# A change to a kernel

A Trainium2 kernel in raw Bass. Each change is traced through the code before it is run; then its result is given, and at the end why.

## The inputs

From the reference program:

~~~python
kernel_name = 'mk_adaln_ffn_d2_seqx_r8_1f5007'
~~~

The reference program's inputs, by name, type and shape:

~~~text
x: float32 [64, 32, 512]
cond_128: float32 [64, 128]
fside_S_0: float32 [32]
L0_cond_weight: float32 [32, 8, 9]
L0_cond_c_weight: float32 [32, 128]
L0_ffn_weight: float32 [512, 512]
L1_cond_W0: float32 [128, 128]
L1_cond_b0: float32 [128]
L1_cond_W1: float32 [128, 128]
L1_cond_b1: float32 [128]
L1_cond_W2: float32 [128, 8]
L1_cond_b2: float32 [8]
L1_cond_weight: float32 [8, 32, 32, 1]
L1_cond_bias_k: float32 [8, 32]
L1_ffn_kernel: bool [512, 512]
L1_ffn_scale: float32 []
~~~

## The kernel

This version passes the check below. Parts that the changes do not touch are left out, as marked.

~~~python
from contextlib import ExitStack
import concourse.bass as bass
from concourse import mybir
P = 128
F32 = mybir.dt.float32
F32R = mybir.dt.float32r
F16 = mybir.dt.float16
U8 = mybir.dt.uint8
ALU = mybir.AluOpType
ACT = mybir.ActivationFunctionType
AX_X = mybir.AxisListType.X
QMAX = 127.0
HALF_BIAS = 1536.0
ROUND = 1.5 * 2.0 ** 23 + 0x6600
TINY = 1.2e-38
def adaln_ffn(nc, x, cond, fside, conv_w, cond_w, ffn0_w, w0, b0, w1, b1, w2, b2, mix_w, mix_b,
              ffn1_w, ffn1_scale, out):
    B, C, L = x.shape
    D = cond.shape[1]
    _, CG, TAPS = conv_w.shape
    G = C // CG
    NK = w2.shape[1]
    NB = P // C
    NT = B // NB
    LC = L // P
    PAD = TAPS // 2
    SH = 2
    MS = (TAPS + 1) // SH
    CH = C // 2
    GH = G // 2
    NR = P // (CH * SH)
    HL = L // SH
    XW = L + 2 * PAD
# ... lines 34 to 43 stand in the diff
    with ExitStack() as ctx:
        def sb(name, shape, dt=F32):
            return ctx.enter_context(nc.sbuf_tensor(name, shape, dt))
        def sem(name):
            return ctx.enter_context(nc.semaphore(name))
        ident = sb("ident", [P, P])
        ident_h = sb("ident_h", [P, P], F16)
# ... lines 51 to 63 stand in the diff
        bias_col = sb("bias_col", [P, 2, NT])
        cond_raw = sb("cond_raw", [B, D])
        cond_w_raw = sb("cond_w_raw", [C, D])
        cond_T = sb("cond_T", [D, B])
        cond_wT = sb("cond_wT", [D, C, SH])
        q_raw = sb("q_raw", [P, LC, L])
        q_round = sb("q_round", [P, LC, L])
        q_max = sb("q_max", [P, 3, LC])
# ... lines 72 to 78 stand in the diff
        w0_sb = sb("w0_sb", [D, P])
        w1_sb = sb("w1_sb", [P, P])
        w2_sb = sb("w2_sb", [P, NK])
        b0_col = sb("b0_col", [P, 1])
        b1_col = sb("b1_col", [P, 1])
        b2_rows = sb("b2_rows", [B, NK])
        mixk = sb("mixk", [NK, C, C])
        mixb = sb("mixb", [NK, C])
        hid = sb("hid", [P, 2, B])
        att = sb("att", [B, 3, NK])
        att_s = sb("att_s", [B, 4])
        att_T = sb("att_T", [NK, B])
        aggb = sb("aggb", [B, 2, C], F32R)
# ... lines 92 to 98 stand in the diff
        row_both = sb("row_both", [P, 2, 2, 2])
        c_scale = sb("c_scale", [P, 2, 2, 2])
        c_inv = sb("c_inv", [P, 2, 2, 2])
        n_scale = sb("n_scale", [P, 2, 2, 2])
        n_high = sb("n_high", [P, 2, 2])
        a_scale = sb("a_scale", [P, NT])
        rounded = sb("rounded", [P, 4, 2, HL])
        xq = sb("xq", [P, 2, 4 * P], F16)
        xr = sb("xr", [P, 4, L])
        delta = sb("delta", [P, 2, L], F16)
        x1 = sb("x1", [P, NX1, L])
        z = sb("z", [P, 2, L])
        z_hi = sb("z_hi", [P, NH, L], F32R)
# ... lines 112 to 124 stand in the diff
        q_in = [sem(f"q_in{a}") for a in range(LC)]
        sign_in = sem("sign_in"); scale_in = sem("scale_in")
        w0_in = sem("w0_in"); b0_in = sem("b0_in"); w1_in = sem("w1_in"); b1_in = sem("b1_in")
        w2_in = sem("w2_in"); b2_in = sem("b2_in"); mixk_in = sem("mixk_in"); mixb_in = sem("mixb_in")
        cond_turned = sem("cond_turned"); cond_copied = sem("cond_copied")
        spread_ready = sem("spread_ready"); conv_turned = sem("conv_turned"); conv_copied = sem("conv_copied")
        ctx_ready = sem("ctx_ready"); fside_copied = sem("fside_copied"); bias_copied = sem("bias_copied")
        h_mm = sem("h_mm"); h_ready = sem("h_ready")
        logits_mm = sem("logits_mm"); soft_step = sem("soft_step"); exp_ready = sem("exp_ready")
        att_ready = sem("att_ready"); att_turned = sem("att_turned"); att_copied = sem("att_copied")
        aggb_mm = sem("aggb_mm"); aggb_hi = sem("aggb_hi"); aggb_lo = sem("aggb_lo"); aggb_rows = sem("aggb_rows")
# ... lines 136 to 146 stand in the diff
        xq_ready = sem("xq_ready"); ffn0_done = sem("ffn0_done"); delta_ready = sem("delta_ready")
        x1_ready = sem("x1_ready"); mix_done = sem("mix_done"); z_ready = sem("z_ready")
        hi_ready = sem("hi_ready"); lo_ready = sem("lo_ready"); ffn1_done = sem("ffn1_done")
        res_ready = sem("res_ready")
        def need(eng, s, value):
# ... lines 152 to 158 stand in the diff
            return FIN[C * ol:C * (ol + 1), :].rearrange("p (o t b) -> p b t o", o=OH, b=NB)[:, b]
        block = ctx.enter_context(nc.Block())
# ... lines 161 to 171 stand in the diff
            def store(t):
                sp.wait_ge(res_ready, t + 1)
                sp.dma_start(out_rows[P * t:P * (t + 1), :], res[:, t % 4, :]).then_inc(stored[t % 4], 16)
            sp.wait_ge(pad_zeroed, 1)
            sp.dma_start(conv_pad[:, :, 1:1 + TAPS], conv_w).then_inc(conv_in, 16)
# ... lines 177 to 206 stand in the diff
        def _(pe):
            def warm(n):
# ... lines 209 to 215 stand in the diff
                pe.wait_ge(h_ready, 1)
                pe.wait_ge(w1_in, 16)
                pe.matmul(SMALL[:, B:2 * B], w1_sb[:], hid[:, 0, :], start=True, stop=True).then_inc(h_mm, 1)
            def logits():
                pe.wait_ge(h_ready, 2)
                pe.wait_ge(w2_in, 16)
                pe.matmul(SMALL[0:B, 2 * B:2 * B + NK], hid[:, 1, :], w2_sb[:], start=True, stop=True)\
                  .then_inc(logits_mm, 1)
            def ffn0_weights(a):
                pe.wait_ge(q_rounded, a + 1)
                need(pe, wq_ready, a - 1)
                for ih in range(2):
                    for p in range(2):
                        first = 4 * P * ih + 2 * p
                        mm = pe.transpose(QTURN[a % 2].bitcast(F16)[:, P * (2 * ih + p):P * (2 * ih + p + 1)],
# ... lines 231 to 239 stand in the diff
                pe.transpose(SMALL[0:NK, 3 * B:4 * B], att[:, 2, :], ident[0:B, 0:B]).then_inc(att_turned, 1)
            def mixing_weights():
                pe.wait_ge(att_copied, 1)
# ... lines 243 to 249 stand in the diff
                                   start=True, stop=True)
                mm.then_inc(agg_mm, 1)
            def spread_bias(n, last_turn):
                pe.wait_ge(aggb_rows, 32)
# ... lines 254 to 282 stand in the diff
                if t in (4, 5, 6):
                    pe.wait_ge(bc_copied, t - 2)
                for g in range(2):
                    for ih in range(2):
                        first = 2 * P * ih
                        turned = TURN[:, 2 * P * ih:2 * P * (ih + 1)].rearrange("i (p j g o) -> i g p j o", p=SH, j=NB, g=2)
                        mm = pe.matmul(turned[:, g], rounded[:, t % 4, g, :].bitcast(F16)[:, first:first + 2 * P:2],
                                       ident_p[:], start=True, stop=True)
                mm.then_inc(turn_done, 1)
            def ffn0_tile(t):
                pe.wait_ge(xq_ready, t + 1)
                need(pe, delta_ready, t)
                for c in range(LC):
                    mm = pe.matmul(ACC, xq[:, t % 2, P * c:P * (c + 1)], wq[:, c, :], start=(c == 0), stop=(c == LC - 1))
                mm.then_inc(ffn0_done, 1)
            def mix_tile(t):
                pe.wait_ge(x1_ready, t + 1)
                need(pe, z_ready, t)
                for c in range(LC):
                    mm = pe.matmul(Z[:, P * c:P * (c + 1)], x1[:, t % NX1, P * c:P * (c + 1)], mix[:, t, :],
                                   start=True, stop=True)
                mm.then_inc(mix_done, 1)
            def ffn1_tile(t):
                pe.wait_ge(hi_ready, t + 1)
                need(pe, res_ready, t)
                for c in range(LC):
                    pe.matmul(FIN, z_hi[:, t % NH, P * c:P * (c + 1)], sign[:, c, :], start=(c == 0), stop=False)
                pe.wait_ge(lo_ready, t + 1)
                for c in range(LC):
                    mm = pe.matmul(FIN, z_lo[:, t % NH, P * c:P * (c + 1)], sign[:, c, :], start=False,
                                   stop=(c == LC - 1))
# ... lines 314 to 374 stand in the diff
                    ffn1_tile(t - 5)
                if t in (5, 6, 7):
                    spread_bias(t - 4, t - 2)
                if 2 <= t - 2 < NT:
                    ffn0_tile(t - 2)
                if 1 <= t - 3 < NT:
                    mix_tile(t - 3)
# ... lines 382 to 424 stand in the diff
            def softmax_first():
                dve.wait_ge(logits_mm, 1)
                dve.wait_ge(b2_in, 16)
                dve.tensor_tensor(att[:, 0, :], SMALL[0:B, 2 * B:2 * B + NK], b2_rows[:], ALU.add).then_inc(soft_step, 1)
                dve.wait_ge(soft_step, 1)
                dve.tensor_reduce(att_s[:, 0:1], att[:, 0, :], AX_X, ALU.max).then_inc(soft_step, 1)
                dve.wait_ge(soft_step, 2)
                dve.tensor_scalar(att_s[:, 1:2], att_s[:, 0:1], -1.0, None, ALU.mult).then_inc(soft_step, 1)
            def softmax_second():
                dve.wait_ge(exp_ready, 1)
                dve.reciprocal(att_s[:, 3:4], att_s[:, 2:3]).then_inc(soft_step, 1)
                dve.wait_ge(soft_step, 4)
                dve.tensor_scalar(att[:, 2, :], att[:, 1, :], att_s[:, 3:4], None, ALU.mult).then_inc(att_ready, 1)
            def attention_copy():
                dve.wait_ge(att_turned, 1)
                dve.tensor_copy(att_T[:], SMALL[0:NK, 3 * B:4 * B]).then_inc(att_copied, 1)
            def mixed_bias():
# ... lines 442 to 444 left out
                dve.tensor_tensor(aggb[:, 1, :], SMALL[0:B, 4 * B:4 * B + C], aggb[:, 0, :].bitcast(F32), ALU.subtract)\
                   .then_inc(aggb_lo, 1)
            def mixing_weights():
                dve.wait_ge(mix_zeroed, 1)
                dve.wait_ge(agg_mm, 1)
                for b in range(NB):
                    last = dve.tensor_copy(mix_block(b, OL - 1), agg_block(b, OL - 1))
# ... lines 452 to 458 stand in the diff
            def scales(t, n):
                q, hs = t // 2 % 2, slice(t % 2, t % 2 + n)
                flat = lambda a: a[:, q, hs, :].rearrange("r h g -> r (h g)")
                done = t + n
                dve.wait_ge(max_done, done)
                dve.stream_shuffle(flat(row_swap), flat(row_max), [i ^ 1 for i in range(32)]).then_inc(swap_done, n)
                dve.wait_ge(swap_done, done)
                dve.scalar_tensor_tensor(out=flat(row_both), in0=flat(row_max), scalar=QMAX * TINY, in1=flat(row_swap),
                                         op0=ALU.max, op1=ALU.max).then_inc(both_done, n)
                dve.wait_ge(both_done, done)
                dve.tensor_scalar(flat(c_scale), flat(row_both), 1.0 / QMAX, None, ALU.mult).then_inc(cscale_done, n)
                dve.wait_ge(cscale_done, done)
                dve.reciprocal(flat(c_inv), flat(c_scale)).then_inc(cinv_done, n)
                dve.stream_shuffle(flat(n_scale), flat(c_scale), [2 * (i % 16) for i in range(32)]).then_inc(nscale_done, n)
                dve.wait_ge(nscale_done, done)
                dve.tensor_scalar(n_high[:, q, hs], n_scale[:, q, hs, 1], low_high[:, 1:2], None, ALU.mult)\
                   .then_inc(nhigh_done, n)
# ... lines 476 to 489 stand in the diff
                need(dve, x1_ready, t - 1)
                dve.scalar_tensor_tensor(out=delta[:, t % 2, :], in0=ACC, scalar=a_scale[:, t:t + 1],
                                         in1=w_scale[:], op0=ALU.mult, op1=ALU.mult).then_inc(delta_ready, 1)
            def mix_bias(t):
                dve.wait_ge(mix_done, t + 1)
                dve.wait_ge(bc_copied, t // 4 + 1)
                need(dve, hi_ready, t - 1)
                need(dve, lo_ready, t - 1)
                dve.tensor_tensor(z[:, t % 2, :].rearrange("p (c r) -> p c r", c=LC),
                                  Z.rearrange("p (c r) -> p c r", c=LC),
                                  aggb_bc[:, t:t + 1, :].to_broadcast([P, LC, P]), ALU.add).then_inc(z_ready, 1)
            def result(t):
                dve.wait_ge(ffn1_done, t + 1)
                need(dve, stored[t % 4], 16 * (t // 4))
# ... lines 504 to 571 stand in the diff
                act.activation(hid[:, n, :], SMALL[:, B * n:B * (n + 1)], ACT.Gelu, bias=bias).then_inc(h_ready, 1)
            def ffn0_weights(a):
                act.wait_ge(q_turned, a + 1)
                act.activation(wq[:, :, P * a:P * (a + 1)],
                               QTURN[a % 2].bitcast(F16)[:, 0:L].rearrange("p (c f) -> p c f", c=LC),
                               ACT.Identity, bias=half_col[:, 0:1]).then_inc(wq_ready, 1)
            def exponentials():
                act.wait_ge(soft_step, 3)
                act.activation(att[:, 1, :], att[:, 0, :], ACT.Exp, bias=att_s[:, 1:2],
                               accum_out=att_s[:, 2:3]).then_inc(exp_ready, 1)
            def mixing_weights():
                act.wait_ge(mix_zeroed, 1)
                act.wait_ge(agg_mm, 1)
                for ol in range(OL - 1):
                    for b in range(NB):
                        last = act.activation(mix_block(b, ol), agg_block(b, ol), ACT.Copy)
                last.then_inc(agg_copied, 1)
            def spread_bias(n):
# ... lines 590 to 603 stand in the diff
                act.activation(xq[:, t % 2, :], TURN, ACT.Identity, bias=half_col[:, 0:1])\
                   .then_inc(xq_ready, 1)
            def high_part(t):
# ... lines 607 to 640 stand in the diff
            pool.wait_ge(ident_part, 1)
            nc.gpsimd.affine_select(out=ident[:], in_=ident[:], compare_op=ALU.not_equal, fill=1.0, base=0,
                                    pattern=[[-1, P]], channel_multiplier=1).then_inc(ident_ready, 1)
            nc.gpsimd.memset(group_mask[:], 1.0).then_inc(mask_part, 1)
            pool.wait_ge(mask_part, 1)
            nc.gpsimd.affine_select(out=group_mask[:], in_=group_mask[:], compare_op=ALU.is_ge, fill=0.0, base=0,
                                    pattern=[[-CG, G]], channel_multiplier=1).then_inc(mask_part, 1)
            pool.wait_ge(mask_part, 2)
# ... lines 649 to 660 stand in the diff
              .then_inc(ident_h_ready, 1)
            nc.gpsimd.memset(row_mask[:], 1.0).then_inc(rowm_part, 1)
            pool.wait_ge(rowm_part, 1)
            nc.gpsimd.affine_select(out=row_mask[:], in_=row_mask[:], compare_op=ALU.is_ge, fill=0.0, base=0,
                                    pattern=[[-CH, 2 * NR]], channel_multiplier=1).then_inc(rowm_part, 1)
# ... lines 666 to 678 stand in the diff
                need(pool, res_ready, t - NX1 + 1)
                nc.gpsimd.tensor_tensor(x1[:, t % NX1, :], xr[:, t % 4, :], delta[:, t % 2, :], ALU.add)\
                  .then_inc(x1_ready, 1)
            def low_part(t):
                pool.wait_ge(hi_ready, t + 1)
# ... lines 684 to 697 stand in the diff
def kernel(**inputs):
    import numpy as _np
# ... lines 700 to 716 left out
~~~

## The check

Each version is built for the chip and then run in the instruction-level simulator with its race detector on. The run must end, and the outputs must be finite and agree with the reference within bounds. A version can fail by a data race, a semaphore race, a deadlock, NaN or inf, wrong values, a read of memory that it has not written, or a refusal by the build. The simulator fills memory that was never written with NaN and refuses most reads of bytes that still belong to an earlier tile.

## Change 1, to the kernel above

~~~diff
--- before.py
+++ after.py
@@ -34,10 +34,10 @@
     OL = P // C
     OH = C // OL
     NQ = B * C // 512
-    NX = 3
+    NX = 2
     NX1 = 6
     NH = 3
-    WARM = (9, 3, 3)
+    WARM = (7, 3)
     assert D == P and CH * SH == C and NR == 4 and MS * SH == TAPS + 1 and NT == 16 and NQ == 4
     x_rows = x.rearrange("b c l -> (b c) l")
     out_rows = out.rearrange("b c l -> (b c) l")
@@ -51,13 +51,14 @@
         ones = sb("ones", [P, P])
         ones_r = sb("ones_r", [2, P], F32R)
         half_col = sb("half_col", [P, 1])
+        table_col = sb("table_col", [P, 2])
         group_mask = sb("group_mask", [C, G])
-        in_half = sb("in_half", [C, GH])
+        fold = sb("fold", [C, CH])
         row_mask = sb("row_mask", [P, 2 * NR])
         low_high = sb("low_high", [P, 2])
         ident_p = sb("ident_p", [P, P], F16)
         conv_pad = sb("conv_pad", [C, CG, TAPS + 3])
-        conv_spread = sb("conv_spread", [C, SH, MS, GH, CG, SH])
+        conv_spread = sb("conv_spread", [C, SH, MS, G, CG, SH])
         conv_st = sb("conv_st", [P, MS, CH, SH])
         fside_row = sb("fside_row", [1, C])
         fside_rep = sb("fside_rep", [1, C, SH])
@@ -72,7 +73,6 @@
         q_inv = sb("q_inv", [P, LC])
         wq = sb("wq", [P, LC, L], F16)
         w_scale = sb("w_scale", [P, L])
-        w_diag = sb("w_diag", [P, LC, P])
         sign_raw = sb("sign_raw", [P, LC, L], U8)
         sign = sb("sign", [P, LC, L], F32R)
         scale_col = sb("scale_col", [P, 1])
@@ -92,7 +92,7 @@
         aggb_row = sb("aggb_row", [2, B * C], F32R)
         aggb_bc = sb("aggb_bc", [P, NT, P])
         mix = sb("mix", [P, NT, P])
-        xs = sb("xs", [P, NX, NB, XW])
+        xs = sb("xs", [P, NX, 2, NB, XW])
         ysb = sb("ysb", [P, 4, 2, HL])
         row_max = sb("row_max", [P, 2, 2, 2])
         row_swap = sb("row_swap", [P, 2, 2, 2])
@@ -112,13 +112,13 @@
         z_lo = sb("z_lo", [P, NH, L], F32R)
         res = sb("res", [P, 4, L])
         ps = ctx.enter_context(nc.psum_tensor("ps", [P, 8, 512], F32))
-        Y = [ps[:, r, 0:HL] for r in range(NR)]
+        Y = [ps[:, r, :] for r in range(NR)]
         TURN, ACC, Z, FIN = ps[:, 4, :], ps[:, 5, :], ps[:, 6, :], ps[:, 7, :]
         SMALL = Z
-        QTURN = [ACC, FIN]
+        QTURN = [ACC, TURN]
         warm_set = sem("warm_set"); pads_set = sem("pads_set"); consts_set = sem("consts_set")
         ident_part = sem("ident_part"); ident_ready = sem("ident_ready"); ident_h_ready = sem("ident_h_ready")
-        mask_part = sem("mask_part"); mask_ready = sem("mask_ready"); half_ready = sem("half_ready")
+        mask_part = sem("mask_part"); mask_ready = sem("mask_ready"); fold_ready = sem("fold_ready"); gelu_table = sem("gelu_table")
         rowm_part = sem("rowm_part"); rowm_ready = sem("rowm_ready"); low_high_ready = sem("low_high_ready")
         mix_zeroed = sem("mix_zeroed"); sign_ready = sem("sign_ready"); pad_zeroed = sem("pad_zeroed")
         cond_in = sem("cond_in"); cond_w_in = sem("cond_w_in"); conv_in = sem("conv_in"); fside_in = sem("fside_in")
@@ -136,11 +136,11 @@
         agg_mm = sem("agg_mm"); agg_copied = sem("agg_copied"); bc_mm = sem("bc_mm"); bc_copied = sem("bc_copied")
         q_maxima = sem("q_maxima"); q_scales = sem("q_scales"); q_floored = sem("q_floored")
         q_inverted = sem("q_inverted"); q_rounded = sem("q_rounded"); q_turned = sem("q_turned")
-        wq_ready = sem("wq_ready"); diag_ready = sem("diag_ready"); wsc_mm = sem("wsc_mm"); wsc_ready = sem("wsc_ready")
-        x_in = [[sem(f"x_in{s}{h}") for h in range(2)] for s in range(NX)]
+        wq_ready = sem("wq_ready"); wsc_mm = sem("wsc_mm"); wsc_ready = sem("wsc_ready")
+        x_in = [[sem(f"x_in{s}{q}") for q in range(2)] for s in range(NX)]
         xr_in = [sem(f"xr_in{s}") for s in range(4)]
         stored = [sem(f"stored{s}") for s in range(4)]
-        conv_done = sem("conv_done"); y_ready = sem("y_ready"); max_done = sem("max_done")
+        pair_done = sem("pair_done"); conv_done = sem("conv_done"); y_ready = sem("y_ready"); max_done = sem("max_done")
         swap_done = sem("swap_done"); both_done = sem("both_done"); cscale_done = sem("cscale_done")
         cinv_done = sem("cinv_done"); nscale_done = sem("nscale_done"); nhigh_done = sem("nhigh_done")
         ascale_done = sem("ascale_done"); quant_done = sem("quant_done"); turn_done = sem("turn_done")
@@ -152,7 +152,7 @@
             if value > 0:
                 eng.wait_ge(s, value)
         def slot(t):
-            return (t // 2) % NX
+            return t // 4 % NX
         def mix_block(b, ol):
             return mix[C * b:C * (b + 1), :, C * b + ol:C * (b + 1):OL]
         def agg_block(b, ol):
@@ -161,11 +161,13 @@
         @block.sync
         def _(sp):
             def load_x(t):
-                need(sp, conv_done, t - 2 * NX + 1)
-                h = t % 2
+                if t // 4 == NX:
+                    sp.wait_ge(pair_done, 2)
+                need(sp, conv_done, t // 4 - NX)
+                q, h = t // 2 % 2, t % 2
                 for s in range(SH):
-                    sp.dma_start(xs[64 * h + s:64 * (h + 1):SH, slot(t), :, PAD - s:PAD - s + L],
-                                 x[NB * t:NB * (t + 1)].rearrange("b c l -> c b l")).then_inc(x_in[slot(t)][h], 16)
+                    sp.dma_start(xs[64 * h + s:64 * (h + 1):SH, slot(t), q, :, PAD - s:PAD - s + L],
+                                 x[NB * t:NB * (t + 1)].rearrange("b c l -> c b l")).then_inc(x_in[slot(t)][q], 16)
             def load_rows(t):
                 need(sp, x1_ready, t - 3)
                 sp.dma_start(xr[:, t % 4, :], x_rows[P * t:P * (t + 1), :]).then_inc(xr_in[t % 4], 16)
@@ -177,30 +179,27 @@
             sp.wait_ge(pads_set, 2)
             load_x(0)
             load_x(1)
-            sp.dma_start(mixk[:], mix_w).then_inc(mixk_in, 16)
-            sp.dma_start(mixb[:], mix_b).then_inc(mixb_in, 16)
+            for a in range(LC):
+                sp.dma_start(q_raw[:, a, :], ffn0_w[P * a:P * (a + 1), :]).then_inc(q_in[a], 16)
+            load_x(2)
+            load_x(3)
             load_rows(0)
             sp.dma_start(sign_raw[:], ffn1_w.rearrange("(a p) f -> p a f", p=P)).then_inc(sign_in, 16)
-            load_x(2)
-            load_x(3)
-            sp.dma_start(scale_col[:], ffn1_scale.partition_broadcast(P)).then_inc(scale_in, 16)
             load_rows(1)
             load_x(4)
             load_x(5)
+            load_x(6)
+            load_x(7)
             load_rows(2)
             load_rows(3)
-            sp.wait_ge(aggb_lo, 1)
-            for h in range(2):
-                sp.dma_start(aggb_row[h:h + 1, :].bitcast(F32).rearrange("a (b o) -> a b o", b=B),
-                             aggb[:, h, :].bitcast(F32)).then_inc(aggb_rows, 16)
-            for t in range(2, NT + 6):
-                if t % 2 == 0 and t + 4 < NT:
+            sp.dma_start(scale_col[:], ffn1_scale.partition_broadcast(P)).then_inc(scale_in, 16)
+            for t in range(4, NT + 5):
+                if t + 4 < NT:
                     load_x(t + 4)
-                    load_x(t + 5)
-                if 4 <= t + 1 < NT:
-                    load_rows(t + 1)
-                if 0 <= t - 6 < NT:
-                    store(t - 6)
+                if t < NT:
+                    load_rows(t)
+                if 0 <= t - 5 < NT:
+                    store(t - 5)
             for s in range(4):
                 sp.wait_ge(stored[s], 16 * (NT // 4))
         @block.tensor
@@ -209,7 +208,6 @@
                 for _ in range(n):
                     pe.matmul(ACC[:, 0:P], ones[:], ones[:], start=True, stop=True)
             def hidden1():
-                pe.wait_ge(bias_copied, 1)
                 pe.wait_ge(w0_in, 16)
                 pe.matmul(SMALL[:, 0:B], w0_sb[:], cond_T[:, 0:B], start=True, stop=True).then_inc(h_mm, 1)
             def hidden2():
@@ -231,9 +229,10 @@
                                           q_round[:, a, :].bitcast(F16)[:, first:first + 4 * P - 3:4], ident_h[:])
                 mm.then_inc(q_turned, 1)
             def ffn0_scales():
-                pe.wait_ge(diag_ready, LC)
+                pe.wait_ge(wq_ready, LC)
                 for a in range(LC):
-                    mm = pe.matmul(TURN[:, P * a:P * (a + 1)], ones[:], w_diag[:, a, :], start=True, stop=True)
+                    mm = pe.matmul(TURN[:, P * a:P * (a + 1)], q_max[:, 1, a:a + 1].to_broadcast([P, P]), ident[:],
+                                   start=True, stop=True)
                 mm.then_inc(wsc_mm, 1)
             def attention():
                 pe.wait_ge(att_ready, 1)
@@ -243,7 +242,6 @@
                 pe.wait_ge(mixk_in, 16)
                 pe.wait_ge(mixb_in, 16)
                 pe.matmul(SMALL[0:B, 4 * B:4 * B + C], att_T[:], mixb[:], start=True, stop=True).then_inc(aggb_mm, 1)
-                pe.wait_ge(wq_ready, LC)
                 for h in range(OH):
                     mm = pe.matmul(FIN[:, B * h:B * (h + 1)],
                                    mixk[:, OL * h:OL * (h + 1), :].rearrange("k o c -> k (o c)"), att_T[:],
@@ -254,29 +252,23 @@
                 pe.wait_ge(consts_set, 2)
                 need(pe, xq_ready, last_turn + 1)
                 pe.matmul(TURN, ones_r[:], aggb_row[:, 512 * n:512 * (n + 1)], start=True, stop=True).then_inc(bc_mm, 1)
-            def conv_inputs(t):
-                pe.wait_ge(x_in[slot(t)][t % 2], 32 * (t // (2 * NX) + 1))
-                need(pe, y_ready, t - 1)
-            def conv_step(t, m):
-                h = t % 2
-                for r in (2 * h, 2 * h + 1):
+            def conv_inputs(n, qs):
+                for q in qs:
+                    pe.wait_ge(x_in[n % NX][q], 64 * (n // NX + 1))
+                need(pe, y_ready, 2 * (4 * n + 2 * qs[0]))
+            def conv_step(n, qs, m):
+                for r in range(NR):
                     for j in range(NB):
-                        mm = pe.matmul(Y[r][C * j:C * (j + 1), :],
+                        mm = pe.matmul(Y[r][C * j:C * (j + 1), HL * qs[0]:HL * (qs[-1] + 1)],
                                        conv_st[C * r:C * (r + 1), m].rearrange("k o p -> k (o p)"),
-                                       xs[C * r:C * (r + 1), slot(t), j, SH * m:SH * m + L - 1:SH],
+                                       xs[C * r:C * (r + 1), n % NX, qs[0]:qs[-1] + 1, j, SH * m:SH * m + L - 1:SH],
                                        start=(m == 0), stop=(m == MS - 1), tile_position=(C * r, C * j))
-                if m == MS - 1:
-                    mm.then_inc(conv_done, 1)
-            def conv_tile(t):
-                conv_inputs(t)
+                return mm
+            def conv(n, qs):
+                conv_inputs(n, qs)
                 for m in range(MS):
-                    conv_step(t, m)
-            def conv_pair(t):
-                conv_inputs(t)
-                conv_inputs(t + 1)
-                for m in range(MS):
-                    conv_step(t, m)
-                    conv_step(t + 1, m)
+                    mm = conv_step(n, qs, m)
+                mm.then_inc(pair_done if n == 0 else conv_done, 1)
             def turn_tile(t):
                 pe.wait_ge(quant_done, t + 1)
                 need(pe, xq_ready, t)
@@ -314,61 +306,66 @@
                 mm.then_inc(ffn1_done, 1)
             pe.wait_ge(warm_set, 1)
             warm(WARM[0])
+            pe.wait_ge(fold_ready, 1)
+            pe.wait_ge(spread_ready, SH * SH)
+            for p in range(SH):
+                for m in range(MS):
+                    for h in range(2):
+                        at = CH * (MS * p + m)
+                        mm = pe.matmul(FIN[64 * h:64 * (h + 1), at:at + CH],
+                                       conv_spread[:, p, m].rearrange("o g c s -> o (g c s)"), fold[:],
+                                       start=True, stop=True, tile_position=(0, 64 * h))
+            mm.then_inc(conv_turned, 1)
             pe.wait_ge(ident_ready, 1)
             pe.wait_ge(cond_in, 16)
             pe.wait_ge(cond_w_in, 16)
             pe.transpose(TURN[:, 0:B], cond_raw[:], ident[0:B, 0:B])
             pe.transpose(TURN[:, B:B + C], cond_w_raw[:], ident[0:C, 0:C]).then_inc(cond_turned, 1)
-            pe.wait_ge(spread_ready, SH * GH)
-            for p in range(SH):
-                for m in range(MS):
-                    mm = pe.transpose(FIN[0:C, C * (MS * p + m):C * (MS * p + m + 1)],
-                                      conv_spread[:, p, m].rearrange("o g c s -> o (g c s)"), ident[0:C, 0:C])
-            mm.then_inc(conv_turned, 1)
             warm(WARM[1])
             pe.wait_ge(cond_copied, 2)
+            hidden1()
             pe.wait_ge(fside_copied, 1)
             for g in range(2):
                 for j in range(NB):
-                    pe.matmul(SMALL[C * j:C * (j + 1), NT * g:NT * (g + 1)],
+                    pe.matmul(FIN[C * j:C * (j + 1), 256 + NT * g:256 + NT * (g + 1)],
                               cond_wT[:, CH * g:CH * (g + 1)].rearrange("d o p -> d (o p)"),
                               cond_T[:, j:B:NB], start=True, stop=False, tile_position=(0, C * j))
                 for j in range(NB):
-                    mm = pe.matmul(SMALL[C * j:C * (j + 1), NT * g:NT * (g + 1)],
+                    mm = pe.matmul(FIN[C * j:C * (j + 1), 256 + NT * g:256 + NT * (g + 1)],
                                    fside_rep[:, CH * g:CH * (g + 1)].rearrange("a o p -> a (o p)"),
                                    ones[0:1, 0:NT], start=False, stop=True, tile_position=(0, C * j))
             mm.then_inc(ctx_ready, 1)
-            warm(WARM[2])
-            pe.wait_ge(conv_copied, 2)
-            conv_tile(0)
-            hidden1()
             hidden2()
+            conv_inputs(0, [0])
+            pe.wait_ge(conv_copied, 1)
+            for m in range(MS):
+                mm = conv_step(0, [0], m)
+                if m == 1:
+                    logits()
+            mm.then_inc(pair_done, 1)
+            attention()
             pe.wait_ge(ident_h_ready, 2)
             ffn0_weights(0)
-            logits()
             ffn0_weights(1)
+            pe.wait_ge(bias_copied, 1)
+            mixing_weights()
             ffn0_weights(2)
             ffn0_weights(3)
-            pe.wait_ge(conv_copied, 3)
-            conv_tile(1)
+            conv(0, [1])
             ffn0_scales()
-            attention()
             pe.wait_ge(wsc_ready, 1)
             turn_tile(0)
-            mixing_weights()
             ffn0_tile(0)
-            conv_pair(2)
             turn_tile(1)
-            pe.wait_ge(aggb_lo, 1)
+            spread_bias(0, 1)
             ffn0_tile(1)
-            spread_bias(0, 1)
             pe.wait_ge(agg_copied, 2)
             mix_tile(0)
             pe.wait_ge(bc_copied, 1)
             pe.wait_ge(sign_ready, 1)
             for t in range(4, NT + 5):
-                if t % 2 == 0 and t < NT:
-                    conv_pair(t)
+                if t % 4 == 0 and t < NT:
+                    conv(t // 4, [0, 1])
                 if 2 <= t - 2 < NT:
                     turn_tile(t - 2)
                 if 0 <= t - 5:
@@ -382,43 +379,41 @@
         @block.vector
         def _(dve):
             dve.memset(conv_pad[:], 0.0).then_inc(pad_zeroed, 1)
-            dve.memset(xs[:, :, :, 0:PAD], 0.0).then_inc(pads_set, 1)
-            dve.memset(xs[:, :, :, PAD + L - 1:XW], 0.0).then_inc(pads_set, 1)
+            dve.memset(xs[:].rearrange("p n q b w -> p (n q b) w")[:, :, 0:PAD], 0.0).then_inc(pads_set, 1)
+            dve.memset(xs[:].rearrange("p n q b w -> p (n q b) w")[:, :, PAD + L - 1:XW], 0.0).then_inc(pads_set, 1)
             dve.memset(ones[:], 1.0).then_inc(warm_set, 1)
             dve.memset(ones_r[:].bitcast(F32), 1.0).then_inc(consts_set, 1)
             dve.memset(half_col[:], -HALF_BIAS).then_inc(consts_set, 1)
             def conv_weights():
+                dve.wait_ge(ident_ready, 1)
+                dve.tensor_tensor(fold[:], ident[0:C, 0:CH], ident[0:C, CH:C], ALU.add).then_inc(fold_ready, 1)
                 dve.wait_ge(mask_ready, 1)
-                dve.tensor_tensor(in_half[:], group_mask[:, 0:GH], group_mask[:, GH:G], ALU.add).then_inc(half_ready, 1)
-                dve.wait_ge(half_ready, 1)
                 dve.wait_ge(conv_in, 16)
+                own = group_mask[:].unsqueeze(1).unsqueeze(3).to_broadcast([C, MS, G, CG])
                 for p in range(SH):
-                    taps = conv_pad[:, :, 1 - p:1 - p + SH * MS].rearrange("o c (m s) -> o m c s", s=SH)
-                    for g in range(GH):
-                        dve.tensor_scalar(conv_spread[:, p, :, g], taps, in_half[:, g:g + 1], None, ALU.mult)\
+                    for s in range(SH):
+                        taps = conv_pad[:, :, 1 - p + s:1 - p + s + SH * MS - 1:SH].rearrange("o c m -> o m c")
+                        dve.tensor_tensor(conv_spread[:, p, :, :, :, s],
+                                          taps.unsqueeze(2).to_broadcast([C, MS, G, CG]), own, ALU.mult)\
                            .then_inc(spread_ready, 1)
-            def conv_copy(g):
-                dve.tensor_copy(conv_st[C * g:C * (g + 1)],
-                                FIN[0:C, 0:SH * MS * C]
-                                .rearrange("k (p m o) -> k m o p", p=SH, m=MS)[:, :, CH * g:CH * (g + 1)])\
+            def conv_copy():
+                dve.wait_ge(conv_turned, 1)
+                dve.tensor_copy(conv_st[:], FIN[:, 0:SH * MS * CH].rearrange("k (p m o) -> k m o p", p=SH, m=MS))\
                    .then_inc(conv_copied, 1)
             def conv_bias():
                 dve.wait_ge(ctx_ready, 1)
-                dve.tensor_copy(bias_col[:], SMALL[:, 0:2 * NT].rearrange("r (g t) -> r g t", g=2)).then_inc(bias_copied, 1)
-            def ffn0_maxima():
-                for a in range(LC):
-                    dve.wait_ge(q_in[a], 16)
-                    dve.tensor_reduce(q_max[:, 0, a:a + 1], q_raw[:, a, :], AX_X, ALU.max, apply_absolute_value=True)\
-                       .then_inc(q_maxima, 1)
-                dve.wait_ge(q_maxima, LC)
-                dve.tensor_scalar(q_max[:, 2, :], q_max[:, 0, :], 1.0 / QMAX, TINY, ALU.mult, ALU.max).then_inc(q_floored, 1)
-                dve.tensor_scalar(q_max[:, 1, :], q_max[:, 0, :], 1.0 / QMAX, None, ALU.mult).then_inc(q_scales, 1)
-                dve.wait_ge(q_floored, 1)
-                dve.reciprocal(q_inv[:], q_max[:, 2, :]).then_inc(q_inverted, 1)
-                dve.wait_ge(q_inverted, 1)
-            def ffn0_round(a):
-                dve.tensor_scalar(q_round[:, a, :], q_raw[:, a, :], q_inv[:, a:a + 1], ROUND, ALU.mult, ALU.add)\
-                   .then_inc(q_rounded, 1)
+                dve.tensor_copy(bias_col[:], FIN[:, 256:256 + 2 * NT].rearrange("r (g t) -> r g t", g=2)).then_inc(bias_copied, 1)
+            def ffn0_maximum(a):
+                dve.wait_ge(q_in[a], 16)
+                dve.tensor_reduce(q_max[:, 0, a:a + 1], q_raw[:, a, :], AX_X, ALU.max, apply_absolute_value=True)\
+                   .then_inc(q_maxima, 1)
+            def ffn0_inverses(h):
+                a = slice(2 * h, 2 * h + 2)
+                dve.wait_ge(q_maxima, 2 * h + 2)
+                dve.tensor_scalar(q_max[:, 2, a], q_max[:, 0, a], 1.0 / QMAX, TINY, ALU.mult, ALU.max).then_inc(q_floored, 1)
+                dve.tensor_scalar(q_max[:, 1, a], q_max[:, 0, a], 1.0 / QMAX, None, ALU.mult).then_inc(q_scales, 1)
+                dve.wait_ge(q_floored, h + 1)
+                dve.reciprocal(q_inv[:, a], q_max[:, 2, a]).then_inc(q_inverted, 1)
             def ffn0_scales():
                 dve.wait_ge(wsc_mm, 1)
                 dve.tensor_copy(w_scale[:], TURN).then_inc(wsc_ready, 1)
@@ -452,7 +447,7 @@
                 last.then_inc(agg_copied, 1)
             def maxima(t):
                 q, h = t // 2 % 2, t % 2
-                dve.wait_ge(y_ready, t + 1)
+                dve.wait_ge(y_ready, 2 * t + 2)
                 need(dve, quant_done, t - 3)
                 dve.tensor_reduce(row_max[:, q, h, :], ysb[:, t % 4], AX_X, ALU.max, apply_absolute_value=True)\
                    .then_inc(max_done, 1)
@@ -476,14 +471,6 @@
                 dve.wait_ge(nhigh_done, done)
                 dve.scalar_tensor_tensor(out=a_scale[:, t:t + n], in0=n_scale[:, q, hs, 0], scalar=low_high[:, 0:1],
                                          in1=n_high[:, q, hs], op0=ALU.mult, op1=ALU.add).then_inc(ascale_done, n)
-            def quantise(t):
-                q, h = t // 2 % 2, t % 2
-                dve.wait_ge(cinv_done, t + 1)
-                need(dve, turn_done, t - 3)
-                for g in range(2):
-                    last = dve.tensor_scalar(rounded[:, t % 4, g, :], ysb[:, t % 4, g, :], c_inv[:, q, h, g:g + 1], ROUND,
-                                             ALU.mult, ALU.add)
-                last.then_inc(quant_done, 1)
             def dequantise(t):
                 dve.wait_ge(ffn0_done, t + 1)
                 dve.wait_ge(ascale_done, t + 1)
@@ -504,68 +491,63 @@
                 dve.scalar_tensor_tensor(out=res[:, t % 4, :], in0=FIN, scalar=scale_col[:, 0:1],
                                          in1=x1[:, t % NX1, :], op0=ALU.mult, op1=ALU.add).then_inc(res_ready, 1)
             conv_weights()
+            conv_copy()
             dve.wait_ge(cond_turned, 1)
             dve.tensor_copy(cond_T[:], TURN[:, 0:B]).then_inc(cond_copied, 1)
             dve.tensor_copy(cond_wT[:], TURN[:, B:B + C].unsqueeze(2).to_broadcast([D, C, SH])).then_inc(cond_copied, 1)
             dve.wait_ge(fside_in, 16)
             dve.tensor_copy(fside_rep[:], fside_row[:].unsqueeze(2).to_broadcast([1, C, SH])).then_inc(fside_copied, 1)
-            dve.wait_ge(conv_turned, 1)
-            conv_copy(0)
-            conv_copy(1)
             conv_bias()
+            ffn0_maximum(0)
+            ffn0_maximum(1)
+            ffn0_inverses(0)
+            softmax_first()
+            ffn0_maximum(2)
+            softmax_second()
+            ffn0_maximum(3)
+            ffn0_inverses(1)
+            attention_copy()
             dve.wait_ge(rowm_ready, 1)
             dve.tensor_reduce(low_high[:], row_mask[:].rearrange("r (k h) -> r h k", h=2), AX_X, ALU.add)\
                .then_inc(low_high_ready, 1)
-            ffn0_maxima()
-            ffn0_round(0)
-            softmax_first()
-            for a in range(1, LC):
-                ffn0_round(a)
             dve.wait_ge(low_high_ready, 1)
             maxima(0)
-            scales(0, 1)
-            quantise(0)
-            softmax_second()
-            ffn0_scales()
-            attention_copy()
             maxima(1)
-            scales(1, 1)
-            quantise(1)
+            scales(0, 2)
             mixed_bias()
             mixing_weights()
-            dequantise(0)
+            ffn0_scales()
             maxima(2)
             maxima(3)
             scales(2, 2)
+            dequantise(0)
             dequantise(1)
-            quantise(2)
-            quantise(3)
             dve.wait_ge(scale_in, 16)
-            mix_bias(0)
             for t in range(4, NT + 5):
+                if 0 <= t - 4 < NT:
+                    mix_bias(t - 4)
                 if t % 2 == 0 and t < NT:
                     maxima(t)
+                if t % 4 == 2 and t < NT:
+                    maxima(t + 1)
+                if t % 2 == 1 and t < NT:
+                    scales(t - 1, 2)
                 if t - 5 >= 0:
                     result(t - 5)
-                if t % 2 == 0 and t < NT:
+                if t % 4 == 0 and t < NT:
                     maxima(t + 1)
-                    scales(t, 2)
                 if 2 <= t - 2 < NT:
                     dequantise(t - 2)
-                if t < NT:
-                    quantise(t)
-                if 1 <= t - 3 < NT:
-                    mix_bias(t - 3)
         @block.scalar
         def _(act):
             act.dma_start(cond_raw[:], cond).then_inc(cond_in, 16)
             act.dma_start(cond_w_raw[:], cond_w).then_inc(cond_w_in, 16)
-            for a in range(LC):
-                act.dma_start(q_raw[:, a, :], ffn0_w[P * a:P * (a + 1), :]).then_inc(q_in[a], 16)
+            act.dma_start(w0_sb[:], w0).then_inc(w0_in, 16)
+            act.dma_start(b0_col[:], b0.rearrange("(c a) -> c a", a=1)).then_inc(b0_in, 16)
+            act.dma_start(w1_sb[:], w1).then_inc(w1_in, 16)
+            act.dma_start(b1_col[:], b1.rearrange("(c a) -> c a", a=1)).then_inc(b1_in, 16)
             act.wait_ge(consts_set, 2)
-            def conv_repeat():
-                act.wait_ge(conv_copied, 2)
-                act.activation(conv_st[2 * C:4 * C], conv_st[0:2 * C], ACT.Copy).then_inc(conv_copied, 1)
+            act.activation(table_col[:, 0:1], half_col[:], ACT.Gelu).then_inc(gelu_table, 1)
             def hidden(n, bias_in, bias):
                 act.wait_ge(h_mm, n + 1)
                 act.wait_ge(bias_in, 16)
@@ -590,14 +572,15 @@
                 act.wait_ge(bc_mm, n + 1)
                 act.activation(aggb_bc[:, 4 * n:4 * (n + 1), :].rearrange("p t r -> p (t r)"), TURN, ACT.Copy)\
                    .then_inc(bc_copied, 1)
-            def convolved(t):
-                act.wait_ge(conv_done, t + 1)
+            def convolved(t, g):
+                if t < 4:
+                    act.wait_ge(pair_done, t // 2 + 1)
+                else:
+                    act.wait_ge(conv_done, t // 4)
                 act.wait_ge(bias_copied, 1)
                 need(act, quant_done, t - 3)
-                for g in range(2):
-                    last = act.activation(ysb[:, t % 4, g, :], Y[2 * (t % 2) + g], ACT.Identity,
-                                          bias=bias_col[:, g, t:t + 1])
-                last.then_inc(y_ready, 1)
+                act.activation(ysb[:, t % 4, g, :], Y[2 * (t % 2) + g][:, HL * (t // 2 % 2):HL * (t // 2 % 2 + 1)],
+                               ACT.Identity, bias=bias_col[:, g, t:t + 1]).then_inc(y_ready, 1)
             def quantised(t):
                 act.wait_ge(turn_done, t + 1)
                 need(act, ffn0_done, t - 1)
@@ -607,34 +590,48 @@
                 act.wait_ge(z_ready, t + 1)
                 need(act, ffn1_done, t - NH + 1)
                 act.activation(z_hi[:, t % NH, :], z[:, t % 2, :], ACT.Copy).then_inc(hi_ready, 1)
-            conv_repeat()
-            convolved(0)
             hidden(0, b0_in, b0_col[:, 0:1])
             hidden(1, b1_in, b1_col[:, 0:1])
+            exponentials()
+            convolved(0, 0)
+            convolved(0, 1)
+            convolved(1, 0)
+            convolved(1, 1)
             ffn0_weights(0)
-            exponentials()
             ffn0_weights(1)
             ffn0_weights(2)
             ffn0_weights(3)
-            convolved(1)
+            mixing_weights()
+            act.wait_ge(aggb_lo, 1)
+            for h in range(2):
+                act.dma_start(aggb_row[h:h + 1, :].bitcast(F32).rearrange("a (b o) -> a b o", b=B),
+                              aggb[:, h, :].bitcast(F32)).then_inc(aggb_rows, 16)
+            convolved(2, 0)
+            convolved(2, 1)
             quantised(0)
-            mixing_weights()
-            convolved(2)
+            convolved(3, 0)
+            convolved(3, 1)
             quantised(1)
-            convolved(3)
             spread_bias(0)
-            high_part(0)
             for t in range(4, NT + 5):
-                if t % 2 == 0 and t < NT:
-                    convolved(t)
+                if t % 4 == 0:
+                    if 0 <= t - 4 < NT:
+                        high_part(t - 4)
+                    if t < NT:
+                        convolved(t, 0)
                 if 2 <= t - 2 < NT:
                     quantised(t - 2)
-                if t % 2 == 0 and t < NT:
-                    convolved(t + 1)
+                if t % 4 != 0 and 0 <= t - 4 < NT:
+                    high_part(t - 4)
                 if t in (5, 6, 7):
                     spread_bias(t - 4)
-                if 1 <= t - 3 < NT:
-                    high_part(t - 3)
+                if t % 4 == 0 and t < NT:
+                    convolved(t, 1)
+                    convolved(t + 1, 0)
+                    convolved(t + 1, 1)
+                if t % 4 in (1, 2) and t < NT:
+                    convolved(t + 1, 0)
+                    convolved(t + 1, 1)
         @block.gpsimd
         def _(pool):
             nc.gpsimd.memset(ident[:], 0.0).then_inc(ident_part, 1)
@@ -649,12 +646,10 @@
             nc.gpsimd.affine_select(out=group_mask[:], in_=group_mask[:], compare_op=ALU.is_ge, fill=0.0,
                                     base=CG - 1, pattern=[[CG, G]], channel_multiplier=-1).then_inc(mask_ready, 1)
             pool.dma_start(fside_row[:], fside.rearrange("(a c) -> a c", a=1)).then_inc(fside_in, 16)
-            pool.dma_start(w0_sb[:], w0).then_inc(w0_in, 16)
-            pool.dma_start(b0_col[:], b0.rearrange("(c a) -> c a", a=1)).then_inc(b0_in, 16)
-            pool.dma_start(w1_sb[:], w1).then_inc(w1_in, 16)
-            pool.dma_start(b1_col[:], b1.rearrange("(c a) -> c a", a=1)).then_inc(b1_in, 16)
             pool.dma_start(w2_sb[:], w2).then_inc(w2_in, 16)
             pool.dma_start(b2_rows[:], b2.partition_broadcast(B)).then_inc(b2_in, 16)
+            pool.dma_start(mixk[:], mix_w).then_inc(mixk_in, 16)
+            pool.dma_start(mixb[:], mix_b).then_inc(mixb_in, 16)
             pool.wait_ge(ident_ready, 1)
             nc.gpsimd.tensor_copy(ident_h[:], ident[:]).then_inc(ident_h_ready, 1)
             nc.gpsimd.tensor_copy(ident_p[:].rearrange("k (p o) -> k p o", p=SH), ident[:].rearrange("k (o p) -> k p o", p=SH))\
@@ -666,13 +661,20 @@
             pool.wait_ge(rowm_part, 2)
             nc.gpsimd.affine_select(out=row_mask[:], in_=row_mask[:], compare_op=ALU.is_ge, fill=0.0,
                                     base=CH - 1, pattern=[[CH, 2 * NR]], channel_multiplier=-1).then_inc(rowm_ready, 1)
-            pool.wait_ge(q_scales, 1)
+            nc.gpsimd.memset(mix[:], 0.0).then_inc(mix_zeroed, 1)
             for a in range(LC):
-                nc.gpsimd.tensor_scalar(w_diag[:, a, :], ident[:], q_max[:, 1, a:a + 1], None, ALU.mult)\
-                  .then_inc(diag_ready, 1)
-            nc.gpsimd.memset(mix[:], 0.0).then_inc(mix_zeroed, 1)
-            pool.wait_ge(sign_in, 16)
-            nc.gpsimd.tensor_scalar(sign[:], sign_raw[:], 2.0, -1.0, ALU.mult, ALU.add).then_inc(sign_ready, 1)
+                pool.wait_ge(q_inverted, a // 2 + 1)
+                nc.gpsimd.tensor_scalar(q_round[:, a, :], q_raw[:, a, :], q_inv[:, a:a + 1], ROUND, ALU.mult, ALU.add)\
+                  .then_inc(q_rounded, 1)
+            def quantise(t):
+                q, h = t // 2 % 2, t % 2
+                pool.wait_ge(cinv_done, t + 1)
+                pool.wait_ge(y_ready, 2 * t + 2)
+                need(pool, turn_done, t - 3)
+                for g in range(2):
+                    last = nc.gpsimd.tensor_scalar(rounded[:, t % 4, g, :], ysb[:, t % 4, g, :], c_inv[:, q, h, g:g + 1], ROUND,
+                                                   ALU.mult, ALU.add)
+                last.then_inc(quant_done, 1)
             def first_sum(t):
                 pool.wait_ge(delta_ready, t + 1)
                 pool.wait_ge(xr_in[t % 4], 16 * (t // 4 + 1))
@@ -684,14 +686,22 @@
                 need(pool, ffn1_done, t - NH + 1)
                 nc.gpsimd.tensor_tensor(z_lo[:, t % NH, :], z[:, t % 2, :], z_hi[:, t % NH, :].bitcast(F32), ALU.subtract)\
                   .then_inc(lo_ready, 1)
+            quantise(0)
+            quantise(1)
+            pool.wait_ge(sign_in, 16)
+            nc.gpsimd.tensor_scalar(sign[:], sign_raw[:], 2.0, -1.0, ALU.mult, ALU.add).then_inc(sign_ready, 1)
+            quantise(2)
+            quantise(3)
             first_sum(0)
             first_sum(1)
-            low_part(0)
             for t in range(4, NT + 5):
+                if 0 <= t - 4 < NT:
+                    low_part(t - 4)
+                if t % 2 == 1 and t < NT:
+                    quantise(t - 1)
+                    quantise(t)
                 if 2 <= t - 2 < NT:
                     first_sum(t - 2)
-                if 1 <= t - 3 < NT:
-                    low_part(t - 3)
 _INS = ['x', 'cond_128', 'fside_S_0', 'L0_cond_weight', 'L0_cond_c_weight', 'L0_ffn_weight', 'L1_cond_W0',
         'L1_cond_b0', 'L1_cond_W1', 'L1_cond_b1', 'L1_cond_W2', 'L1_cond_b2', 'L1_cond_weight',
         'L1_cond_bias_k', 'L1_ffn_kernel', 'L1_ffn_scale']
~~~

### Trace

1. Hunks in order.
   - Constants NX=2 and WARM. New `table_col`, `fold`; `conv_spread` gets G groups; `w_diag` goes.
   - `xs` becomes [P, 2, 2, NB, XW]. Y[r] is now a full bank. QTURN[1] moves from FIN to TURN.
   - New semaphores `fold_ready`, `gelu_table`, `pair_done`; `x_in` is indexed by pair q.
   - SP: new load order and gates. PE: folded weight matmuls, ctx in FIN columns 256 up, conv over four tiles, `ffn0_scales` from `q_max`.
   - DVE: `conv_copy`, split maxima and inverses, new order. ACT: `y_ready` per half, the `aggb_row` DMA. Pool: rounding and `quantise`.

2. Sizes. The asserts give C=32, NB=4, B=64, CH=16. L is 512 because `TURN` holds it and `xq` is 4*P, so LC=4, HL=256. The numbers below take TAPS=7, MS=4. `xs` goes from 24864 to 33152 bytes per partition, `conv_spread` grows about 1 KiB, `w_diag` returns 2 KiB. The large buffers sum to roughly 165 KiB, far from 208.

3. Are the folded weights right? `conv_spread[o,g',c,s]` is zero unless o lies in group g'. `fold` has ones at o=f and o=f+16. Row k of the product has 64 values (g',c,s). The lower half of k meets only o<16 and the upper half only o>=16, so each sum has at most one nonzero term. Rows 0..31 are half 0 and 32..63 half 1, repeated at 64. That is r=2h+g, as `conv_st[C * r:...]` expects. `taps` starts at 1-p+s, at most 2, and ends at 9 of 10 columns. Each DVE operand has three free dims. Four increments meet `spread_ready` SH*SH=4. The output is 64 partitions at 0 or 64, K=32 at row 0, matching `tile_position=(0, 64 * h)`.

4. FIN sharing. The weight product uses columns 0..127. `conv_copy` reads them on DVE before the copy that raises `fside_copied`. VectorE is strict FIFO, per the Trainium skill's PSUM page, and PE waits `fside_copied` before the ctx matmuls. The next writer is `mixing_weights`, filling 512 columns after `pe.wait_ge(bias_copied, 1)`. The bank is free each time.

5. Z (SMALL) without the removed `bias_copied` wait in `hidden1`: ctx has left that bank. `hidden2` waits `h_ready` 1, `logits` 2, `attention` `att_ready`, `mixing_weights` `att_copied`. Each PE write thus follows the previous reader. `logits` inside the m loop touches Z while the open groups are in banks 0..3, so no bit of theirs is cleared.

6. TURN as QTURN[1]. The cond copies end at `cond_copied` 2, which PE waits. `ffn0_weights(3)` needs `wq_ready` 2, and `ffn0_scales` waits 4. `turn_tile(0)` follows `wsc_ready`. `spread_bias(0, 1)` needs `xq_ready` 2, and `bc_copied` 1 guards `turn_tile(2)`. Nothing overlaps.

7. Does PE read `q_max[:, 1]` without a wait on `q_scales`? The chain is: scales op, then reciprocal (`q_inverted`) on the same DVE FIFO, Pool rounding, `q_rounded`, PE turn, ACT `wq_ready` 4. The scales op for h=1 precedes reciprocal 2, which rounding a=2 waits. Ordered transitively. The product is sum over k of q_max[k]·ident[k,n] = q_max[n] in every row, the values the diagonal form gave.

8. x loads. Four DMAs of 16 per (slot, q) make 64; PE waits 64*(n//2+1). Tiles 8..11 overwrite slot 0 after `pair_done` 2, tiles 12..15 slot 1 after `conv_done` 1. No later increment can fill an earlier wait. Pads 0..2 and 514..517 are set before any load, s=1 writes 2..513, and the highest column read is 516.

9. Conv banks. Pair 0 writes columns 0..255. Pair 1 writes 256..511 of the same banks after `y_ready` 4, so ACT has finished the first half. n=1 needs 8, n=2 16, n=3 24. Each bank receives one row tile, and pair 0's groups are closed before pair 1 starts. `convolved(4)` waits `conv_done` 1 and `convolved(15)` 3, which match. The [2,256] moving operand has the 512 elements of the output.

10. Does quantise on Pool break a ring? `ysb` slot t%4 is rewritten after `quant_done` t-3. `c_inv` pair t, t+1 is rewritten after `maxima(t+1)` has seen t-2, so both tiles four back are done. `rounded` uses `turn_done` t-3. `scales` adds 2, so `cinv_done` t+1 holds for both tiles. Operands are SBUF fp32, legal for GpSimd. An increment on `last` covers g=0, since each core runs its share in order.

11. Startup cycle? ACT runs hidden, exponentials, convolved 0 and 1, wq 0..3, mixing, then waits `aggb_lo`. DVE reaches `mixed_bias` after maxima 0 and 1, which need `y_ready` 4, already given. PE `mixing_weights` precedes `ffn0_weights(2)` and needs only `att_copied`. Pool zeroes `mix` first and rounds once `q_inverted` rises. `turn_tile(0)` gets quant 1 after `scales(0, 2)`. PE takes `aggb_rows` 32 from ACT, whose `quantised(0)` and `(1)` need only `turn_done` 1 and 2. It runs.

12. Loop t=4: PE conv(1), turn 2, ffn0 2, mix 1. DVE mix_bias 0 needs `mix_done` 1, given before the loop. `maxima(4)` needs y 10; ACT gives it after `quantised(2)`, whose turn follows conv(1).
   t=5: scales(4,2) releases Pool's quantise 4 and 5; result 0 needs ffn1 0, with hi and lo 1.
   t=6: `maxima(7)` needs y 16, after ACT `spread_bias(2)`, which needs PE past ffn1 1 with `res_ready` 1. All available.
   t=8: conv(2) needs y 16; high_part 4 needs `mix_bias(4)`, which has `mix_done` 5, hi 3, lo 3.
   t=15: the last scales and quantise, 14 and 15. t=19: mix_bias 15. t=20: ffn1 15, result 15, store 15. SP stores t-5 after `load_x(t + 4)`, whose gate `conv_done` 1 is met at t=4. No cycle appears.

13. ACT and DVE both read FIN after `agg_mm`; these are reads against reads with disjoint `mix` targets, and the change adds no writer beside them. Gelu of -1536 goes to `table_col`, never read, and stays finite. Moved DMAs w0, b0, w1, b1, mixk, mixb and q_raw keep their waits.

14. Weighing. No place led to a failure. The riskiest new access is PE's read of `q_max[:, 1]` without `q_scales`, closed by `pe.wait_ge(wq_ready, LC)` through the reciprocal. Next is the half-bank reuse in Y, closed by `need(pe, y_ready, 2 * (4 * n + 2 * qs[0]))`. The remaining doubt is builder treatment of the 32-by-64 tile and the step-0 stationary operand, on which the printed lines raise no conflict. The forecast is a pass.

Verdict before the run: it passes the check (chance of passing: 82 in 100).

### Result

The version passed the check. It also gave the right result on a Trainium2 chip.

## Why change 1 passed

A near version deadlocked:

~~~text
DeadlockException: Deadlock detected!
simulate(): machine quiescent with 7 timeline(s) still parked — deadlock:
  Core 0: SP waits for PE, PE waits for SP.
  Core 0: SP is stuck at I-71 (DMACopy, kernel.py:167): conv_done (Sem180) is 0 and must be >= 1. PE I-559 (Matmult, kernel.py:260) would add 1, but comes 80 instructions after I-479, where PE is stuck; 2 more instructions would add to it.
  Core 0: PE is stuck at I-479 (EventSemaphore, just before kernel.py:260): x_in10 (Sem169) is 0 and must be >= 64. SP I-71 (DMACopy, kernel.py:167) would add 16, but SP is stuck at it; 7 more instructions would add to it.
[cut]
~~~

From that version to this one:

~~~diff
--- before.py
+++ after.py
@@ -162,5 +162,7 @@
         def _(sp):
             def load_x(t):
-                need(sp, conv_done, t // 4 - NX + 2)
+                if t // 4 == NX:
+                    sp.wait_ge(pair_done, 2)
+                need(sp, conv_done, t // 4 - NX)
                 q, h = t // 2 % 2, t % 2
                 for s in range(SH):
~~~

The riskiest place is SP's gate in `load_x`. `conv_done` is raised only for n of 1 and up (`pair_done if n == 0 else conv_done`), so the first tiles must not wait on it.

- Tiles 4..7 fill slot 1 for the first time. `need(sp, conv_done, t // 4 - NX)` asks for -1, so nothing is waited.
- Tiles 8..11 reuse slot 0. `sp.wait_ge(pair_done, 2)` holds them until both pairs of n = 0 are convolved: the inline `conv_step(0, [0], m)` loop and `conv(0, [1])`.
- Tiles 12..15 reuse slot 1 and need `conv_done` 1, given by `conv(1, [0, 1])`.

The near version used `t // 4 - NX + 2`, which is `t // 4` with `NX = 2`. Tile 4 then needs `conv_done` 1. The message shows this: SP at I-71 finds `conv_done` 0, and PE at I-479 finds `x_in10` 0 of 64. The counts agree. Tiles 4, 5, 12 and 13 give eight DMAs, I-71 and "7 more". `conv_done` has three increments, from n = 1, 2 and 3, PE I-559 and "2 more".

The rule comes from the code: a slot's first fill may not wait on an increment whose producer consumes that fill. The message confirms it.

The trace in hindsight. Step 8 decided it, with the gates for tiles 8..15; neither it nor steps 11 and 12 ran SP through tiles 4..7, where the near version stops.

- Step 3, "Row k of the product has 64 values": k takes 64 values; each row holds 16 sums.
- Step 11, "needs only `att_copied`": it also waits `mixk_in`, `mixb_in` and, just before, `bias_copied`. None depends on a later PE step.
- Step 13, "these are reads against reads": the PSUM page counts two reads of one bank and quadrant as a collision. ACT takes `ol` 0..2 and DVE `OL - 1` = 3, so with C=32 the quadrants differ.

`TAPS` = 7 in steps 2, 3, 4 and 8 is an assumed value, and the message points to 9: it puts the last matmul of `conv(1, [0, 1])` 80 instructions after the wait at I-479, where `MS` = 4 gives only 64 matmuls and `MS` = 5 gives 80. The byte and column counts of those steps shift, but their conclusions hold: the weight product then ends at FIN column 159, still below 256. The pass settles step 14's doubt about the 32-by-64 tile and step-0 stationary operand, on the chip too.

To carry over. When a ring gets fewer slots and its completion count is split over two semaphores, compute the load gate for the first fill of each slot and for the first reuse, and check that its producer does not need that load.
